# A change to a kernel

A Trainium2 kernel in raw Bass. Each change is traced through the code before it is run; then its result is given, and at the end why.

## The inputs

From the reference program:

~~~python
kernel_name = 'mk_early_fusion_d2_tok_img512_r4_8cd5a3'
~~~

The reference program's inputs, by name, type and shape:

~~~text
x: float32 [16, 112, 112, 3]
txt: float32 [16, 77, 128]
L0_tok_conv_w: float32 [16, 16, 15, 128]
L0_tok_conv_b: float32 [128]
L0_tok_gamma: float32 [128]
L0_tok_beta: float32 [128]
L0_tok_dense_w: float32 [128, 128]
L0_tok_dense_b: float32 [128]
L0_attn_in_proj_w: float32 [384, 128]
L0_attn_in_proj_b: float32 [384]
L0_attn_out_proj_w: float32 [128, 128]
L0_attn_out_proj_b: float32 [128]
L0_attn_t: float32 [8]
L0_ffn_Wr: float32 [128, 4]
L0_ffn_br: float32 [4]
L0_ffn_Wgate: float32 [4, 128, 4]
L0_ffn_bgate: float32 [4, 4]
L0_ffn_W1: float32 [16, 128, 512]
L0_ffn_W3: float32 [16, 128, 512]
L0_ffn_W2: float32 [16, 512, 128]
L1_attn_Wx0: float32 [128, 1280]
L1_attn_Wh0: float32 [256, 1280]
L1_attn_b0: float32 [1280]
L1_attn_Wx1: float32 [256, 1280]
L1_attn_Wh1: float32 [256, 1280]
L1_attn_b1: float32 [1280]
L1_attn_Wfc: float32 [256, 128]
L1_attn_bfc: float32 [128]
L1_ffn_W1: float32 [8, 128, 256]
L1_ffn_b1: float32 [8, 256]
L1_ffn_W2: float32 [8, 256, 128]
L1_ffn_b2: float32 [8, 128]
L1_ffn_Wg: float32 [128, 8]
L1_ffn_bg: float32 [8]
~~~

## The kernel

This version passes the check below. Parts that the changes do not touch are left out, as marked.

~~~python
import math
from contextlib import ExitStack
import concourse.bass as bass
from concourse import mybir
F32 = mybir.dt.float32
F32R = mybir.dt.float32r
BF16 = mybir.dt.bfloat16
F16 = mybir.dt.float16
I32 = mybir.dt.int32
ALU = mybir.AluOpType
ACT = mybir.ActivationFunctionType
AX = mybir.AxisListType.X
P = 128
BATCH, SIDE, COLORS = 16, 112, 3
# ... lines 15 to 19 left out
SEQ = PATCHES + WORDS
TOKENS = SEQ * BATCH
NBLK = 4
BLK = TOKENS // NBLK
TILES = TOKENS // SEQ
D = 128
# ... lines 26 to 40 left out
KH = RH // P
# ... lines 42 to 49 left out
H_SCALE = 1024.0
W_SCALE = 64.0
ROUND = 4
LAG = 3
HID_SCALE = 4.0
# ... lines 55 to 63 left out
NT1 = (TOKENS + E1 * (P - 1)) // P
XR = XW2 // 2 + 8
F_ROW = 2 * F0
X1_LOADS = (0, 1, 3, 7, 12, 17, NT1)
CONV_B, GAMMA, BETA, DENSE_B, OUT_B, FC_B, QKV_B = 0, 1, 2, 3, 4, 5, 6
FB1 = QKV_B + 6
NCOLS = FB1 + E1 * C1
C_ID, C_DIST, C_SEL = 0, P, P + SEQ
# ... lines 72 to 77 left out
def build(nc, taps_in, patches_in, txt_in, cols_in, const_in, dense_in, qkvw_in, outw_in, heads_in, w0_in,
# ... lines 79 to 83 left out
    with ExitStack() as ctx:
# ... lines 85 to 94 left out
        def sg(name):
            if name not in sems:
                sems[name] = ctx.enter_context(nc.semaphore(name))
            return sems[name]
# ... lines 99 to 105 left out
        bank = [b[:, :] for b in low_banks] + [quad[:, i, :] for i in range(4)]
        stream = sb("stream", [P, TOKENS])
        xn = sb("xn", [P, TOKENS])
        mean_mat = sb("mean_mat", [P, P])
        cols = sb("cols", [P, NCOLS])
        const = sb("const", [P, NCONST])
        eps = sb("eps", [P, 3])
        half_mean = sb("half_mean", [P, 2, 32])
        spread_row = sb("spread_row", [P, 2, P])
        warm = sb("warm", [P, 1])
        one = sb("one", [P, 1])
        ident = const[:, C_ID:C_ID + P]
# ... lines 118 to 128 left out
            def view(words, parts=P):
                a = over[0:parts, at[0]:at[0] + words]
                at[0] += words
                assert at[0] <= end, (at[0], end)
                return a
            return view, at
        view, at = region(0)
        sq = view(NBLK * BLK).rearrange("p (u n) -> p u n", u=NBLK)
# ... lines 137 to 144 left out
        view, at = region(LOADED)
# ... lines 146 to 148 left out
        view, at = region(STAGE + 2 * W0, LOADED)
# ... lines 150 to 160 left out
        view, at = region(STAGE)
# ... lines 162 to 188 left out
        view, at = region(REC_AT + 4 * W0, X16_AT)
        tile_hot = view(COMBOS * NT // 2, SEQ).bitcast(F16).rearrange("p (c n) -> p c n", c=COMBOS)
        view, at = region(PAIR_AT)
# ... lines 192 to 194 left out
        view, at = region(PAIR_AT)
# ... lines 196 to 205 left out
        view, at = region(0, POST, post)
        hist = view(KH * TOKENS).rearrange("p (t n) -> p t n", t=SEQ)
# ... lines 208 to 221 left out
        fc_w = view(KH * D).rearrange("p (k n) -> p k n", k=KH)
# ... lines 223 to 225 left out
        view, at = region(Y_AT, POST, post)
        y_all = view(COMBOS * D, SEQ).rearrange("p (t k d) -> p t k d", k=PICKS, t=TILES)
        mixed = view(TILES * D, SEQ).rearrange("p (t d) -> p t d", t=TILES)
        view, at = region(X16_AT)
        f_raw = view(E1 * F0).rearrange("p (e n) -> p e n", e=E1)
        b2 = view(E1 * F_ROW // 2, 1).bitcast(F16).rearrange("p (e s d) -> p e s d", e=E1, s=F_ROW // D)
# ... lines 232 to 237 stand in the diff
        xrow16 = xrow.rearrange("p t n -> p (t n)").bitcast(F16).rearrange("p (t n) -> p t n", t=TILES)
        xs = view(NT1 * XR).rearrange("p (t n) -> p t n", t=NT1)
        xs16 = xs.rearrange("p t n -> p (t n)").bitcast(F16).rearrange("p (t n) -> p t n", t=NT1)
        ID = D
        PADS = NT1
# ... lines 243 to 245 left out
        view, at = region(REC_AT)
        fc_sb = view(2 * BLK).rearrange("p (u n) -> p u n", u=2)
# ... lines 248 to 256 left out
        expert1_at = view(2 * NT1, 1).bitcast(I32).rearrange("p (a i) -> p a i", a=2)
# ... lines 258 to 260 left out
        y1_sb = view(NT1 * D).rearrange("p (i d) -> p i d", i=NT1)
        assert at[0] <= X16_AT
        view, at = region(0, POST, post)
# ... lines 264 to 269 left out
        def col(i):
            return cols[:, i:i + 1]
        def blk(t, j):
            return t[:, j * BLK:(j + 1) * BLK]
# ... lines 274 to 278 left out
        AGAIN = {"tok": 0, "ln1": 0, "ln2": 0, "ln3": 0, "ln4": 1}
        STAGES = {"tok": 1, "ln1": 2, "ln2": 3, "ln3": 4, "ln4": 5}
        NORM = {"tok": 0, "ln1": 2, "ln2": 2 + NBLK, "ln3": 2 + 2 * NBLK, "ln4": 2 + 3 * NBLK}
        def normed(eng, tag, blocks=NBLK):
            eng.wait_ge(sg("normed"), NORM[tag] + AGAIN[tag] + blocks)
        def norm_pe(pe, tag, src, banks, wait, between=lambda: None):
            n = len(src)
            for j in range(n):
                wait(pe, j)
                pe.matmul(banks[j][:, 0:src[j].shape[1]], mean_mat[:, :], src[j], start=True, stop=True
                          ).then_inc(sg("mean"), 1)
            pe.wait_ge(sg("spread_row"), SPREAD_ROWS)
            for j in range(n):
                variance_of(pe, tag, j, src[j].shape[1] // 2, banks[n])
            between()
            pe.wait_ge(sg("inverted"), STAGES[tag] + AGAIN[tag])
            for j in range(n):
                scale_of(pe, j, src[j].shape[1] // 2, banks[j])
        def variance_of(pe, tag, j, width, out):
            pe.wait_ge(sg("squared"), NORM[tag] + j + 1)
            for h in range(2):
                ins = pe.matmul(out[32 * j:32 * j + 32, 0:width], half_mean[:, h, :],
                                sq[:, j, h * width:(h + 1) * width], start=h == 0, stop=h == 1)
            ins.then_inc(sg("variance"), 1)
        def scale_of(pe, j, width, out):
            part = slice(32 * j, 32 * j + 32)
            for h in range(2):
                ins = pe.matmul(out[:, h * width:(h + 1) * width], spread_row[part, h, :],
                                sq[part, 0, 0:width], start=True, stop=True)
            ins.then_inc(sg("scale_ps"), 1)
        def norm_act(act, tag, dst, banks, e, between=lambda: None):
            n = len(dst)
            act.wait_ge(sg("filled"), 5)
            act.activation(warm[:, :], warm[:, :], ACT.Sqrt)
            for j in range(n):
                act.wait_ge(sg("centred"), NORM[tag] + j + 1)
                act.activation(sq[:, j, 0:dst[j].shape[1]], dst[j], ACT.Square).then_inc(sg("squared"), 1)
            between()
            act.wait_ge(sg("variance"), NORM[tag] + n)
            width = dst[0].shape[1] // 2
            act.activation(sq[0:32 * n, 0, 0:width], banks[n][0:32 * n, 0:width], ACT.Sqrt,
                           bias=eps[0:32 * n, e:e + 1]).then_inc(sg("deviation"), 1)
        def norm_dve(dve, tag, src, dst, banks, between=lambda: None, ahead=lambda: None):
            n = len(dst)
            for j in range(n):
                dve.wait_ge(sg("mean"), NORM[tag] + j + 1)
                dve.tensor_tensor(dst[j], src[j], banks[j][:, 0:src[j].shape[1]], ALU.subtract
                                  ).then_inc(sg("centred"), 1)
            ahead()
            dve.wait_ge(sg("deviation"), STAGES[tag])
            width = dst[0].shape[1] // 2
            dve.reciprocal(sq[0:32 * n, 0, 0:width], sq[0:32 * n, 0, 0:width]).then_inc(sg("inverted"), 1)
            between()
            for j in range(n):
                dve.wait_ge(sg("scale_ps"), NORM[tag] + AGAIN[tag] + j + 1)
                dve.tensor_tensor(dst[j], dst[j], banks[j][:, 0:src[j].shape[1]], ALU.mult).then_inc(sg("normed"), 1)
        xn_blocks = [blk(xn, j) for j in range(NBLK)]
        st_blocks = [blk(stream, j) for j in range(NBLK)]
        conv_blocks = [conv[:, j * EBLK:(j + 1) * EBLK] for j in range(2)]
        emb_blocks = [emb[:, j * EBLK:(j + 1) * EBLK] for j in range(2)]
        PARTS = (slice(0, RCH // 2), slice(RCH // 2, RCH))
# ... lines 340 to 359 left out
        def w_high(act, e):
# ... lines 361 to 363 left out
            act.activation(w_half(e, 0), w_raw(e), ACT.Copy, scale=W_SCALE).then_inc(sg("w_high"), 1)
            if e in LOW_POOL:
                act.activation(w_raw(e), w_raw(e), ACT.Copy, scale=W_SCALE).then_inc(sg("w_scaled"), 1)
        def w_low_pool(pool, e):
            pool.wait_ge(sg("w_scaled"), LOW_POOL.index(e) + 1)
            pool.tensor_tensor(w_half(e, 1), w_raw(e), w_half(e, 0), ALU.subtract).then_inc(sg("w_low"), 1)
        def w_low_dve(dve, e):
            dve.wait_ge(sg("w_high"), e + 1)
            dve.scalar_tensor_tensor(out=w_half(e, 1), in0=w_raw(e), scalar=W_SCALE, in1=w_half(e, 0),
                                     op0=ALU.mult, op1=ALU.subtract).then_inc(sg("w_low_dve"), 1)
# ... lines 374 to 387 left out
        def tok_pool(pool):
            pool.memset(mean_mat[:, :], 1.0 / D).then_inc(sg("filled"), 1)
            pool.memset(eps[:, 0:1], 1e-3).then_inc(sg("filled"), 1)
            pool.memset(eps[:, 1:2], 1e-5).then_inc(sg("filled"), 1)
# ... lines 392 to 396 left out
            pool.memset(warm[:, :], 0.0).then_inc(sg("filled"), 1)
            pool.memset(eps[:, 2:3], 1e-5 / H_SCALE ** 2).then_inc(sg("filled"), 1)
# ... lines 399 to 411 left out
        def tok_pe(pe):
# ... lines 413 to 424 left out
            norm_pe(pe, "tok", conv_blocks, bank[2:6], lambda e, j: e.wait_ge(sg("conv_sb"), j + 1))
# ... lines 426 to 436 left out
        def distance_bias(dve):
# ... lines 438 to 444 left out
            dve.reciprocal(slope[:, 3, :], slope[:, 2, :]).then_inc(sg("slope"), 1)
# ... lines 446 to 451 left out
        def tok_dve(dve):
# ... lines 453 to 467 left out
            dve.tensor_copy(const16[:, K_ID:K_ID + P], ident).then_inc(sg("const16"), 1)
# ... lines 469 to 581 left out
        def att_act(act):
# ... lines 583 to 586 left out
            def step(m, u):
# ... lines 588 to 592 left out
                if here(m, 3, BATCH + 2):
                    for a in range(2):
# ... lines 595 to 597 left out
                        act.activation(attT[:, a].rearrange("p j k -> p (j k)"), bank[2 + a][0:SEQ, 0:HALF * SEQ],
                                       ACT.Copy).then_inc(sg(f"turned{a}"), 1)
                if here(m, 0, BATCH - 1):
# ... lines 601 to 603 left out
                    for w in range(4):
                        ins = act.activation(qk[:, u % 2, w, :], bank[0][:, w * SEQ:(w + 1) * SEQ], ACT.Identity,
                                             bias=col(QKV_B + w))
# ... lines 607 to 617 left out
        def att_dve(dve):
            norm_dve(dve, "ln1", [st_blocks[j] for j in WORDS_FIRST], [xn_blocks[j] for j in WORDS_FIRST], bank)
            dve.wait_ge(sg("decay"), 1)
            def step(m, u):
# ... lines 622 to 637 left out
                if here(m, 2, BATCH + 1):
# ... lines 639 to 642 left out
                    dve.reciprocal(srec[:, v, :], ssum[:, v, :]).then_inc(sg("srec"), 1)
# ... lines 644 to 649 left out
            for j in range(NBLK):
                dve.wait_ge(sg("projected"), j + 1)
                dve.scalar_tensor_tensor(out=st_blocks[j], in0=bank[2 + j][:, 0:BLK], scalar=col(OUT_B),
                                         in1=st_blocks[j], op0=ALU.add, op1=ALU.add).then_inc(sg("attended"), 1)
# ... lines 654 to 666 left out
        HALF_BLK = BLK // 2
# ... lines 668 to 674 left out
        AFTER = {"taken": 1, "logit_shift": 2, "expert_f": 3, "place": 4, "expert_at": 5, "src_row": 6, "dst_row": 7,
# ... lines 676 to 689 left out
        def ffn_sp(sp):
# ... lines 691 to 706 left out
            for w in range(7):
                if w == 0:
                    sp.wait_ge(sg("inverted"), STAGES["ln2"])
                    sp.wait_ge(sg("scale_ps"), NORM["ln2"] + NBLK)
# ... lines 711 to 720 left out
        def ffn_pool(pool):
            for e in LOW_POOL[3:]:
                w_low_pool(pool, e)
            for c in range(COMBOS // 2):
                if c == 0:
                    pool.wait_ge(sg("route_dve"), AFTER["place"])
# ... lines 727 to 740 left out
            pool.wait_ge(sg("route_dve"), AFTER["src_row"])
            for i in range(LOOK):
                fetch(i)
            pool.wait_ge(sg("route_dve"), AFTER["dst_row"])
# ... lines 745 to 751 left out
        def ffn_pe(pe):
            norm_pe(pe, "ln2", st_blocks, bank, lambda e, j: e.wait_ge(sg("attended"), j + 1))
# ... lines 754 to 765 left out
            pe.wait_ge(sg("route_dve"), AFTER["taken"])
# ... lines 767 to 773 left out
            pe.wait_ge(sg("route_dve"), AFTER["expert_f"])
            pe.transpose(EXPERT[0:1, 0:SEQ], expert_f[:, 1:2], ident[0:SEQ, 0:SEQ]).then_inc(sg("route_pe"), 1)
# ... lines 776 to 790 left out
            def expert_of(i):
                return nc.values_load(expert_at[0:1, i:i + 1], engines=(mybir.EngineType.PE,), min_val=0,
                                      max_val=(E0 - 1) * 2 * W0,
                                      skip_runtime_bounds_check_because="expert_f is the minimum with the last expert")
# ... lines 795 to 816 left out
            pe.wait_ge(sg("route_dve"), AFTER["expert_at"])
            pe.wait_ge(sg("w_low"), len(LOW_POOL))
            pe.wait_ge(sg("w_low_dve"), len(LOW_DVE) - len(LATE))
            at_of = {0: expert_of(0)}
            for i in range(PE_AHEAD):
                turn(i)
            pe.wait_ge(sg("route_dve"), AFTER["dst_row"])
# ... lines 824 to 847 left out
            pe.wait_ge(sg("bias"), 1)
            for t in range(TILES):
# ... lines 850 to 857 left out
                if t >= QUARTER and t % QUARTER == 1:
                    centre_pe(j - 1, j).then_inc(sg("mean"), 1)
            centre_pe(NBLK - 1, NBLK, slice(0, HALF_BLK))
            centre_pe(NBLK - 1, NBLK + 1, slice(HALF_BLK, BLK)).then_inc(sg("mean"), 1)
            variance_of(pe, "ln3", NBLK - 2, HALF_BLK, LN3_ROWS)
            variance_of(pe, "ln3", NBLK - 1, HALF_BLK, LN3_ROWS)
            pe.wait_ge(sg("inverted"), STAGES["ln3"])
            pe.wait_ge(sg("centred"), LN3 + 1)
            pe.matmul(LN3_BANK[0][:, FIRST_COLS], spread_row[0:32, 0, :], sq[0:32, 0, FIRST_COLS], start=True, stop=True
                      ).then_inc(sg("scale_ps"), 1)
        def rest_of_scales(pe):
            pe.wait_ge(sg("inverted"), STAGES["ln3"] + 1)
            pe.wait_ge(sg("normed"), LN3 + 1)
            pe.matmul(LN3_BANK[0][:, FIRST.stop * BATCH:HALF_BLK], spread_row[0:32, 0, :],
                      sq[0:32, 0, FIRST.stop * BATCH:HALF_BLK], start=True, stop=True)
            pe.matmul(LN3_BANK[0][:, HALF_BLK:BLK], spread_row[0:32, 1, :], sq[0:32, 0, 0:HALF_BLK], start=True, stop=True
                      ).then_inc(sg("scale_ps"), 1)
            for j in range(1, NBLK):
                pe.wait_ge(sg("centred"), LN3 + j + 1)
                scale_of(pe, j, HALF_BLK, LN3_BANK[j])
        def ffn_act(act):
# ... lines 879 to 881 left out
            for j in range(NBLK):
                act.wait_ge(sg("rows_ps"), j + 1)
                act.activation(x16[:, j * QUARTER:(j + 1) * QUARTER, 0, :],
                               bank[ROWS_BANK[j]][0:SEQ, :].rearrange("p (t d) -> p t d", t=QUARTER), ACT.Copy,
                               scale=H_SCALE).then_inc(sg("x16_high"), 1)
            act.wait_ge(sg("route_dve"), AFTER["logit_shift"])
# ... lines 888 to 890 left out
            def turned(i):
# ... lines 892 to 894 left out
                act.activation(xT[:, i % 4, :], T_bank, ACT.Copy).then_inc(sg("xT"), 1)
            def high(i):
# ... lines 897 to 899 left out
                act.activation(hidT[:, i % 2, 0, :], hidT_bank[i % 2], ACT.Copy).then_inc(sg("hid_high"), 1)
# ... lines 901 to 923 left out
            def centred(j):
                act.wait_ge(sg("mean"), LN3 + j + 1)
                act.activation(sq[:, j, 0:BLK], LN3_BANK[j][:, 0:BLK], ACT.Square).then_inc(sg("squared"), 1)
                act.activation(xn_blocks[j], LN3_BANK[j][:, 0:BLK], ACT.Copy).then_inc(sg("centred"), 1)
# ... lines 928 to 939 left out
            act.wait_ge(sg("variance"), LN3 + NBLK)
            act.activation(sq[:, 0, 0:HALF_BLK], LN3_ROWS[:, 0:HALF_BLK], ACT.Sqrt, bias=eps[:, 2:3],
                           scale=1.0 / H_SCALE ** 2).then_inc(sg("deviation"), 1)
        def route(dve):
# ... lines 944 to 950 left out
            dve.wait_ge(sg("route_pe"), AFTER["logits"])
# ... lines 952 to 976 left out
            dve.tensor_tensor(by_expert(taken[:, 0:EW]), per_group(groups(second)[:, :, 0, :]),
                              groups(second)[:, :, 1:, :], ALU.mult).then_inc(sg("route_dve"), 1)
# ... lines 979 to 982 left out
            dve.tensor_tensor(prob, logit0, spread(top_p[:, 0, :]), ALU.subtract).then_inc(sg("route_dve"), 1)
            def rows_low(j):
                dve.wait_ge(sg("x16_high"), j + 1)
                dve.scalar_tensor_tensor(out=x16[:, j * QUARTER:(j + 1) * QUARTER, 1, :],
                                         in0=bank[ROWS_BANK[j]][0:SEQ, :].rearrange("p (t d) -> p t d", t=QUARTER),
                                         scalar=H_SCALE, in1=x16[:, j * QUARTER:(j + 1) * QUARTER, 0, :],
                                         op0=ALU.mult, op1=ALU.subtract).then_inc(sg("x16_low"), 1)
            def tiles(a):
                return tiles_of[:, a, 8:8 + E0]
            dve.wait_ge(sg("route_pe"), AFTER["prefix"])
# ... lines 993 to 1004 left out
            dve.tensor_scalar(expert_f[:, 1:2], expert_f[:, 0:1], float(E0 - 1), float(2 * W0), ALU.min, ALU.mult
                              ).then_inc(sg("route_dve"), 1)
# ... lines 1007 to 1014 left out
            dve.scalar_tensor_tensor(out=place[:, 2, :], in0=place[:, 1, :], scalar=-float(P), in1=place[:, 0, :],
                                     op0=ALU.mult, op1=ALU.add).then_inc(sg("route_dve"), 1)
            dve.wait_ge(sg("route_dve"), AFTER["place"])
# ... lines 1018 to 1026 left out
            dve.wait_ge(sg("route_pe"), AFTER["expert_ps"])
            dve.tensor_copy(expert_at, EXPERT[0:1, 0:NT]).then_inc(sg("route_dve"), 1)
# ... lines 1029 to 1035 left out
            dve.wait_ge(sg("route_pe"), AFTER["table"])
            link(dve, dve.tensor_reduce(src_f, TABLE[:, 0:PICKS * NT].rearrange("p (k i) -> p i k", k=PICKS), AX, ALU.add))
            dve.tensor_scalar(src_row, src_f, -1.0, 0.0, ALU.add, ALU.max).then_inc(sg("route_dve"), 1)
# ... lines 1039 to 1046 left out
            dve.scalar_tensor_tensor(out=dst_row, in0=row_f[:, 0:NT], scalar=-1.0, in1=src_f, op0=ALU.add, op1=ALU.add
                                     ).then_inc(sg("route_dve"), 1)
# ... lines 1049 to 1057 left out
            link(dve, dve.reciprocal(top_p[:, 1, :], top_p[:, 0, :]))
            link(dve, dve.tensor_tensor(pick, pick, spread(top_p[:, 1, :]), ALU.mult))
            picks = pick.rearrange("p (t i) k -> p t i k", t=TILES)
            link(dve, dve.tensor_scalar(picks[:, :, 0, :], picks[:, :, 0, :], 1.0 / (float(GROUPS) ** 0.5 * HID_SCALE * W_SCALE), None,
# ... lines 1062 to 1069 left out
        def ffn_dve(dve):
            norm_dve(dve, "ln2", st_blocks, xn_blocks, bank)
            route(dve)
            def low(i):
                dve.wait_ge(sg("hid_high"), i + 1)
                dve.tensor_tensor(hidT[:, i % 2, 1, :], hidT_bank[i % 2], hidT[:, i % 2, 0, :], ALU.subtract
# ... lines 1076 to 1082 left out
            for i in range(NT + 3):
                if i >= 3:
                    keep(i - 3)
                if i < NT:
# ... lines 1087 to 1090 left out
                    dve.scalar_tensor_tensor(out=hid[:, i % 2, :], in0=bank[2 + i % 2],
                                             scalar=HID_SCALE / (H_SCALE * W_SCALE), in1=silu[:, i % 2, :],
# ... lines 1093 to 1098 left out
                if w is not None:
                    dve.wait_ge(sg("rec_high"), w + 1)
                    for part, scale in REC_PARTS:
                        ins = dve.scalar_tensor_tensor(out=rec_w[:, w, 1, part], in0=rec_raw[:, part], scalar=scale,
                                                       in1=rec_w[:, w, 0, part], op0=ALU.mult, op1=ALU.subtract)
                    ins.then_inc(sg("rec_low"), 1)
            biases(dve)
            for g in range(TILES // 2):
# ... lines 1107 to 1119 left out
                if g >= 2 and g % 2 == 0:
                    j = g // 2 - 1
                    add_rows(dve, st_blocks[j], bank[MIX_BANK[j]][:, 0:BLK], j + 1)
            add_rows(dve, st_blocks[NBLK - 1][:, 0:HALF_BLK], bank[MIX_BANK[NBLK - 1]][:, 0:HALF_BLK], NBLK)
            add_rows(dve, st_blocks[NBLK - 1][:, HALF_BLK:BLK], bank[1][:, 0:HALF_BLK], NBLK + 1)
# ... lines 1125 to 1127 left out
        def biases(dve):
            dve.tensor_tensor(centre, ident, mean_mat[:, :], ALU.subtract).then_inc(sg("bias"), 1)
            dve.wait_ge(sg("recb_in"), 16)
            for s in range(3):
                link(dve, dve.tensor_copy(bias_cast[0:96, :, s, :], bias_raw[0:96]))
                if s < 2:
                    link(dve, dve.tensor_tensor(bias_raw[0:96], bias_raw[0:96], bias_cast[0:96, :, s, :], ALU.subtract))
            for s in range(3):
                dve.tensor_copy(bias_part[32 * s:32 * s + 32], bias_cast[32 * s:32 * s + 32, :, s, :])
            for step in range(PAIR):
                for part, scale in ((slice(0, 2 * KH), H_SCALE * W_SCALE / 2), (slice(2 * KH, GCH), H_SCALE * W_SCALE)):
                    ins = dve.tensor_scalar(
                        bias_sel[0:96, :].rearrange("p (m s b) -> p m s b", m=GCH, s=PAIR)[:, part, step, :],
                        const[0:96, C_SEL:C_SEL + GW].rearrange("p (m b) -> p m b", m=GCH)[:, part],
                        scale, None, ALU.mult)
# ... lines 1143 to 1149 stand in the diff
        def pair_banks(l, q):
            return bank[4 * l + 2 * q], bank[4 * l + 2 * q + 1]
        def wave(eng, both):
            for t in range(2 * BEHIND):
# ... lines 1154 to 1159 left out
        def rec_sp(sp):
            sp.wait_ge(sg("routed"), NBLK + 1)
            sp.dma_start(fc_w, fcw_in).then_inc(sg("fcw_in"), 16)
            sp.dma_start(b2_row, fb2_in.rearrange("(z e) d -> z e d", z=1)).then_inc(sg("fg_in"), 16)
            sp.dma_start(fg_w, fg_in).then_inc(sg("fg_in"), 16)
            sp.dma_start(fg_b, fgb_in.broadcast_to([SEQ, E1])).then_inc(sg("fg_in"), 16)
            for u in range(2):
                half = slice(u * E1 // 2, (u + 1) * E1 // 2)
                sp.dma_start(f_raw[:, half, :], f_in[half].rearrange("e p n -> p e n")).then_inc(sg("f_in"), 16)
        def rec_pool(pool):
            normed(pool, "ln3", 1)
            def load(t, q):
                if here(t, 2 * PAIR, SEQ):
                    pool.wait_ge(sg("pre_y0"), t - 3)
                if isinstance(t, int) and t in (FIRST.stop, FIRST.stop + PAIR):
                    normed(pool, "ln3", 2 if t == FIRST.stop else NBLK + 1)
# ... lines 1176 to 1180 left out
                pool.tensor_tensor(xcur_parts[:, q, :, 1, :], rows, xcur_parts[:, q, :, 0, :], ALU.subtract
                                   ).then_inc(sg("xcur"), PAIR)
            load(0, 0)
            def both(t, u):
                if u % PAIR == 0 and here(t, 0, SEQ - 4):
                    load(t + PAIR, 1 - u // PAIR)
                if here(t, BEHIND + 1, SEQ + BEHIND):
# ... lines 1188 to 1190 left out
                    pool.tensor_copy(hist_k[:, :, bass.ds(t - BEHIND - 1, 1), :].rearrange("p k t b -> p k (t b)"),
                                     hfull[:, 1, v, :].rearrange("p (k b) -> p k b", k=KH)
                                     ).then_inc(sg("hist"), 1)
            for t in range(2 * BEHIND):
                both(t, t % 4)
            with pool.Fori(2, SEQ // 4) as i:
                for u in range(4):
# ... lines 1198 to 1203 stand in the diff
            def chunks(l, q, w, operand, out, which):
                x, y = pair_banks(l, q)
                for m in which:
                    at = (x, m * 64) if m < XCH else (y, (m - XCH) * 64)
# ... lines 1208 to 1214 left out
            BOTH = slice(0, PAIR * 2 * BATCH)
# ... lines 1216 to 1220 left out
                                  "p (a b) -> p a b", b=BATCH), start=True, stop=False, skip_group_check=True)
            def own(l, t, u, states):
                out = slice(u % PAIR * 32, u % PAIR * 32 + 32)
                for which, name in ((IFC, "pre_x"), (OM, "pre_y")):
# ... lines 1225 to 1238 stand in the diff
            start_bias(0, 0)
            pe.wait_ge(sg("xcur"), PAIR)
            chunks(0, 0, WX0, xcur[:, 0], BOTH, IFC).then_inc(sg("pre_x0"), 1)
            chunks(0, 0, WX0, xcur[:, 0], BOTH, OM).then_inc(sg("pre_y0"), 1)
            rest_of_scales(pe)
            def both(t, u):
# ... lines 1245 to 1260 left out
                if here(t, PAIR, SEQ + 1):
                    if odd == 0:
                        if isinstance(t, int) and t in (PAIR, 2 * PAIR):
                            normed(pe, "ln3", t + 1)
                        start_bias(1, 1 - q)
                        if isinstance(t, int) and t == SEQ:
# ... lines 1267 to 1269 left out
                    else:
                        for which, name in ((IFC[1:], "pre_x1"), (OM, "pre_y1")):
                            mm = from_first(q, 1, which)
                            if isinstance(t, int) and t == PAIR + 1:
                                mm.then_inc(sg(name), 1)
# ... lines 1275 to 1282 stand in the diff
            def gates_x(l, n):
                act.wait_ge(sg(f"sum_x{l}"), n)
                act.activation(gates[:, l, 0:3 * SW], pre[:, l, 0:3 * SW], ACT.Tanh, scale=UNSCALE
                               ).then_inc(sg(f"gates{l}"), 1)
            def gate_out(l, n):
                act.wait_ge(sg(f"sum_y{l}"), 2 * n - 1)
                act.activation(gates[:, l, OUT:OUT + SW], pre[:, l, 3 * SW:4 * SW], ACT.Sigmoid, scale=UNSCALE)
            def memory(l, n):
                act.wait_ge(sg(f"sum_y{l}"), 2 * n)
                act.activation(gates[:, l, MEM:MEM + SW], pre[:, l, 4 * SW:5 * SW], ACT.Tanh, scale=UNSCALE
                               ).then_inc(sg(f"tanh_c{l}"), 1)
            def cell_of(l, n):
                act.wait_ge(sg(f"cell{l}"), n)
                act.activation(tanh_c[:, l], gates[:, l, CELL:CELL + SW], ACT.Tanh, scale=0.5).then_inc(sg(f"tanh_c{l}"), 1)
            def both(t, u):
                for l, n, there in ((0, t + 1, here(t, 0, SEQ - 1)),
                                    (1, t - BEHIND + 1, here(t, BEHIND, SEQ + BEHIND - 1))):
                    if there:
                        gates_x(l, n)
# ... lines 1302 to 1318 stand in the diff
                dve.wait_ge(sg("centred"), LN3 + j + 1)
                dve.wait_ge(sg("scale_ps"), LN3 + n + 1)
                dve.tensor_tensor(xn_blocks[j][:, cols_of], xn_blocks[j][:, cols_of], LN3_BANK[j][:, cols_of], ALU.mult
                                  ).then_inc(sg("normed"), 1)
            for l in range(2):
                dve.memset(gates[:, l, CELL:CELL + SW], 0.0).then_inc(sg("cell_zero"), 1)
            dve.wait_ge(sg("cell_zero"), 2)
            dve.wait_ge(sg("deviation"), STAGES["ln3"])
            dve.reciprocal(sq[:, 0, FIRST_COLS], sq[:, 0, FIRST_COLS]).then_inc(sg("inverted"), 1)
            apply(0)
            rest = slice(FIRST.stop * BATCH, HALF_BLK)
            dve.reciprocal(sq[:, 0, rest], sq[:, 0, rest]).then_inc(sg("inverted"), 1)
# ... lines 1331 to 1338 left out
            def products(l, n):
                dve.wait_ge(sg(f"gates{l}"), n)
                dve.scalar_tensor_tensor(out=prod[:, l], in0=gates[:, l, 0:2 * SW], scalar=1.0,
                                         in1=gates[:, l, CAND:CAND + 2 * SW], op0=ALU.add, op1=ALU.mult
                                         ).then_inc(sg(f"part{l}"), 1)
            def new_cell(l, n):
                dve.wait_ge(sg(f"part{l}"), n * 3 - 2)
# ... lines 1346 to 1350 left out
            def new_state(l, n, u):
                if l == 1 and isinstance(n, int) and n > SEQ - 6:
                    dve.wait_ge(sg("hist"), n - 4)
                dve.wait_ge(sg(f"tanh_c{l}"), 2 * n - 1)
                dve.scalar_tensor_tensor(out=out_h[:, l], in0=gates[:, l, OUT:OUT + SW], scalar=H_SCALE,
                                         in1=tanh_c[:, l], op0=ALU.mult, op1=ALU.mult).then_inc(sg(f"part{l}"), 1)
            def store_state(l, n, u):
                dve.wait_ge(sg(f"part{l}"), n * 3 - 1)
# ... lines 1359 to 1363 left out
                dve.scalar_tensor_tensor(out=high, in0=mem, scalar=H_SCALE, in1=scaled, op0=ALU.mult, op1=ALU.add)
                dve.scalar_tensor_tensor(out=full, in0=mem, scalar=H_SCALE, in1=scaled, op0=ALU.mult, op1=ALU.add
                                         ).then_inc(sg(f"part{l}"), 1)
            def store_low(l, n, u):
                dve.wait_ge(sg(f"part{l}"), n * 3)
                dve.tensor_tensor(pair_of(l, u)[:, :, 1, :], hfull[:, l, u, :].rearrange("p (k b) -> p k b", k=KH),
                                  pair_of(l, u)[:, :, 0, :], ALU.subtract).then_inc(sg(f"state{l}"), 1)
            def both(t, u):
# ... lines 1372 to 1377 left out
                if first_layer:
                    sum_part(0, n0, u, "x")
                if ending:
                    store_state(1, n1 - 1, v)
                if first_layer:
# ... lines 1383 to 1388 stand in the diff
                    sum_part(0, n0, u, "y", KH, KH)
                    new_state(0, n0, u)
                if second_layer:
                    sum_part(1, n1, u, "x")
                if first_layer:
# ... lines 1394 to 1397 left out
                    store_low(0, n0, u)
                if isinstance(t, int) and t < NBLK:
                    apply(t + 1)
                if second_layer:
                    products(1, n1)
# ... lines 1403 to 1412 stand in the diff
        T1_banks = [bank[b].bitcast(F16)[:, 0:XW2] for b in (0, 1)]
        up1_banks = [bank[b][:, 0:H1] for b in (2, 3)]
        y1_banks = [bank[b][:, 0:2 * D].rearrange("p (s d) -> p s d", s=2) for b in (4, 5)]
        OUT1_BANK = (6, 7, 0, 1)
        TURN_AHEAD1, DOWN_LAG1 = 2, 2
        x1_load = [next(g for g in range(len(X1_LOADS) - 1) if i < X1_LOADS[g + 1]) for i in range(NT1)]
        def last_sp(sp):
# ... lines 1420 to 1429 left out
            sp.wait_ge(sg("y1_out"), 16 * NT1)
            for j in range(NBLK):
                sp.dma_start(y1[:, j * QUARTER:(j + 1) * QUARTER, :],
                             y1_dram[j * BLK:(j + 1) * BLK, :].rearrange("(p t) d -> p t d", p=SEQ)
                             ).then_inc(sg(f"y1_in{j}"), 16)
            for j in range(NBLK):
                sp.wait_ge(sg("final"), j + 1)
                sp.dma_start(blk(out, j), st_blocks[j]).then_inc(sg("out"), 16)
            sp.wait_ge(sg("out"), NBLK * 16)
        def last_pool(pool):
            pool.wait_ge(sg("centred"), NORM["ln4"] + NBLK)
# ... lines 1441 to 1448 left out
            pool.wait_ge(sg("route_dve"), AFTER["slot"])
            for t in range(TILES):
# ... lines 1451 to 1454 left out
                if t == TILES // 2 - 1:
                    pool.memset(warm[:, :], 0.0).then_inc(sg("numbers"), 1)
            for i in range(NT1):
                pool.wait_ge(sg("y_sb"), NT + i + 1)
                pool.indirect_dma_start(y1_dram, bass.IndirectOffsetOnAxis(
                    xs[:, i, ID:ID + 1].bitcast(mybir.dt.uint32), 0), y1_sb[:, i, :], None).then_inc(sg("y1_out"), 16)
        KEPT = 44
        def keep_clock(pe, out, n):
            for _ in range(n):
# ... lines 1464 to 1471 stand in the diff
                mm = pe.matmul(bank[7][0:SEQ, t * E1:(t + 1) * E1], xn[:, t * SEQ:(t + 1) * SEQ], fg_w,
                               start=True, stop=True)
                if t % 2 == 1 and t < TILES - 2:
                    keep_clock(pe, bank[6], 1)
            mm.then_inc(sg("f_logits"), 1)
            def rows_of(j):
                for t in range(j * QUARTER, (j + 1) * QUARTER):
                    mm = pe.transpose(bank[ROWS1_BANK[j]][0:SEQ, t % QUARTER * D:(t % QUARTER + 1) * D],
                                      xn[:, t * SEQ:(t + 1) * SEQ], ident)
# ... lines 1481 to 1483 left out
            pe.wait_ge(sg("route_dve"), AFTER["taken1"])
# ... lines 1485 to 1493 left out
            pe.wait_ge(sg("route_dve"), AFTER["expert1_f"])
            for a in range(2):
                mm = pe.transpose(EXPERT1[0:1, a * SEQ:(a + 1) * SEQ], expert1_f[:, 1 + a:2 + a], ident[0:SEQ, 0:SEQ])
# ... lines 1497 to 1504 left out
            def expert_of(i):
                return nc.values_load(expert1_at[0:1, 0, i:i + 1], engines=(mybir.EngineType.PE,), min_val=0,
                                      max_val=(E1 - 1) * F_ROW,
                                      skip_runtime_bounds_check_because="expert1_f is the minimum with the last expert")
# ... lines 1509 to 1520 left out
            def down(i, r):
# ... lines 1522 to 1526 left out
                for c in range(C1):
                    hh, hl = (hid1T[:, i % 3, s, c * P:(c + 1) * P] for s in range(2))
                    both = weights[:, :, H1 + c * P:H1 + (c + 1) * P]
                    pe.matmul(y_bank, hh, both, start=c == 0, stop=False, skip_group_check=True)
                    pe.matmul(y_bank[:, 0], hl, both[:, 0], start=False, stop=False, skip_group_check=True)
# ... lines 1532 to 1545 stand in the diff
                if i + TURN_AHEAD1 < NT1:
                    turn(i + TURN_AHEAD1)
                if i < NT1:
                    up(i, at_of[i])
                if i >= DOWN_LAG1:
                    down(i - DOWN_LAG1, at_of[i - DOWN_LAG1])
            for t in range(TILES):
# ... lines 1553 to 1555 left out
                mm = pe.transpose(bank[OUT1_BANK[j]][:, t % QUARTER * SEQ:(t % QUARTER + 1) * SEQ], y1[:, t, :],
                                  ident[0:SEQ, 0:SEQ])
# ... lines 1558 to 1560 left out
        def f_high(act, e):
            act.activation(fw[:, e * F_ROW:e * F_ROW + F0], f_raw[:, e, :], ACT.Copy, scale=W_SCALE
                           ).then_inc(sg("f_high"), 1)
        def f_low(dve, e):
            dve.wait_ge(sg("f_high"), e + 2)
            high = fw[:, e * F_ROW:e * F_ROW + F0]
            dve.scalar_tensor_tensor(out=fw[:, e * F_ROW + F0:(e + 1) * F_ROW], in0=f_raw[:, e, :], scalar=W_SCALE,
                                     in1=high, op0=ALU.mult, op1=ALU.subtract).then_inc(sg("f_low"), 1)
        def b2_low(dve):
            dve.wait_ge(sg("f_high"), 1)
            dve.scalar_tensor_tensor(out=b2[:, :, 1, :], in0=b2_row, scalar=HID_SCALE * W_SCALE, in1=b2[:, :, 0, :],
                                     op0=ALU.mult, op1=ALU.subtract).then_inc(sg("f_low"), 1)
            dve.tensor_scalar(f_bias, cols[:, FB1:FB1 + E1 * C1], HID_SCALE, None, ALU.mult).then_inc(sg("f_bias"), 1)
        def last_act(act):
            def first_halves():
# ... lines 1576 to 1582 stand in the diff
            for j in range(NBLK):
                act.wait_ge(sg("rows_ps"), NBLK + j + 1)
                act.activation(xrow16[:, j * QUARTER:(j + 1) * QUARTER, 0:D],
                               bank[ROWS1_BANK[j]][0:SEQ, :].rearrange("p (t d) -> p t d", t=QUARTER), ACT.Copy,
                               scale=H_SCALE).then_inc(sg("x16_high"), 1)
            def turned(i):
# ... lines 1589 to 1591 left out
                act.activation(x1T[:, i % 4, :], T1_banks[i % 2], ACT.Copy).then_inc(sg("xT"), 1)
# ... lines 1593 to 1596 left out
            act.wait_ge(sg("route_dve"), AFTER["expert1"])
# ... lines 1598 to 1600 left out
            for i in range(NT1):
                if i + TURN_AHEAD1 < NT1:
# ... lines 1603 to 1607 left out
                for c in range(C1):
                    ins = act.activation(hid1[:, i % 2, c * P:(c + 1) * P], up1_banks[i % 2][:, c * P:(c + 1) * P], ACT.Relu,
                                         bias=f_bias[:, bass.ds(r + c, 1)], scale=HID_SCALE / (H_SCALE * W_SCALE))
                ins.then_inc(sg("f_relu"), 1)
                act.wait_ge(sg("f_relu"), i + 1)
                if i >= 3:
                    act.wait_ge(sg("y_ps"), NT + i - 2)
                act.activation(hid1T[:, i % 3, 0, :], hid1[:, i % 2, :], ACT.Copy).then_inc(sg("f_hid_high"), 1)
        def last_dve(dve):
            def first_halves():
# ... lines 1618 to 1624 stand in the diff
                return tiles1[:, a, 8:8 + E1]
            def rows_low(j):
                dve.wait_ge(sg("x16_high"), NBLK + j + 1)
                dve.scalar_tensor_tensor(out=xrow16[:, j * QUARTER:(j + 1) * QUARTER, D:2 * D],
                                         in0=bank[ROWS1_BANK[j]][0:SEQ, :].rearrange("p (t d) -> p t d", t=QUARTER),
                                         scalar=H_SCALE, in1=xrow16[:, j * QUARTER:(j + 1) * QUARTER, 0:D],
                                         op0=ALU.mult, op1=ALU.subtract).then_inc(sg("x16_low"), 1)
# ... lines 1632 to 1635 left out
            dve.wait_ge(sg("fg_in"), 48)
# ... lines 1637 to 1644 left out
            dve.tensor_tensor(taken_tiles, chosen, spread(best[:, 1]), ALU.is_equal).then_inc(sg("route_dve"), 1)
            rows_low(0)
            rows_low(1)
            dve.wait_ge(sg("route_pe"), AFTER["prefix1"])
            link(dve, dve.tensor_scalar(tiles(5), PREFIX1[0:SEQ, EW1:EW1 + E1], 1.0 / P, 0.5 - 0.5 / P, ALU.mult, ALU.add))
            link(dve, dve.tensor_scalar(tiles(0), tiles(5), WHOLE, WHOLE, ALU.add, ALU.subtract))
            for a in range(3):
                link(dve, dve.tensor_tensor(tiles(a + 1), tiles(a), tiles1[:, a, 8 - (1 << a):8 - (1 << a) + E1], ALU.add))
            link(dve, dve.tensor_tensor(tiles(5), tiles(3), tiles(0), ALU.subtract))
# ... lines 1654 to 1659 left out
            dve.tensor_copy(slot, slot_f).then_inc(sg("route_dve"), 1)
# ... lines 1661 to 1663 left out
            dve.tensor_scalar(expert1_f[:, 2:3], expert1_f[:, 0:1], float(E1 - 1), float(C1), ALU.min, ALU.mult
                              ).then_inc(sg("route_dve"), 1)
            rows_low(2)
            rows_low(3)
            dve.wait_ge(sg("route_pe"), AFTER["expert1_ps"])
            dve.tensor_copy(expert1_at, EXPERT1[0:1, 0:2 * SEQ].rearrange("p (a i) -> p a i", a=2)[:, :, 0:NT1]
                            ).then_inc(sg("route_dve"), 1)
            for e in range(LOW_AHEAD, E1):
                f_low(dve, e)
            def low(i):
# ... lines 1674 to 1676 left out
                dve.tensor_tensor(hid1T[:, i % 3, 1, :], hid1[:, i % 2, :], hid1T[:, i % 3, 0, :], ALU.subtract
# ... lines 1678 to 1682 left out
            for i in range(NT1 + DOWN_LAG1):
                if i >= DOWN_LAG1:
                    keep(i - DOWN_LAG1)
                if i < NT1:
                    low(i)
            for j in range(NBLK):
                dve.wait_ge(sg("out_ps"), j + 1)
                rows = st_blocks[j].rearrange("d (p t) -> d t p", t=QUARTER)
                dve.scalar_tensor_tensor(out=rows, in0=bank[OUT1_BANK[j]][:, 0:BLK].rearrange("d (t p) -> d t p", t=QUARTER),
                                         scalar=1.0 / (HID_SCALE * W_SCALE), in1=rows, op0=ALU.mult, op1=ALU.add
# ... lines 1693 to 1793 left out
~~~

## The check

Each version is built for the chip and then run in the instruction-level simulator with its race detector on. The run must end, and the outputs must be finite and agree with the reference within bounds. A version can fail by a data race, a semaphore race, a deadlock, NaN or inf, wrong values, a read of memory that it has not written, or a refusal by the build. The simulator fills memory that was never written with NaN and refuses most reads of bytes that still belong to an earlier tile.

## Change 1, to the kernel above

~~~diff
--- before.py
+++ after.py
@@ -232,6 +232,7 @@
         b2_row = view(E1 * D, 1).rearrange("p (e d) -> p e d", e=E1)
         f_bias = view(E1 * C1)
         ones = view(P // 2, 1).bitcast(F16)
+        centre1 = view(P)
         view, at = region(Y_AT, POST, post)
         fw = view(E1 * F_ROW // 2).bitcast(F16)
         xrow = view(TILES * XR, SEQ).rearrange("p (t n) -> p t n", t=TILES)
@@ -1143,7 +1144,13 @@
                 ins.then_inc(sg("bias"), 1)
         BEHIND = 2 * PAIR
         FC_BANK = (2, 3, 0, 1)
-        FC_AFTER = {SEQ - 1: ((0, 0),), SEQ + 1: ((0, 1),), SEQ + 2: ((1, 0), (1, 1)), SEQ + 3: ((2, 0), (2, 1))}
+        LN4_BANKS = [bank[i] for i in (*FC_BANK, 4)]
+        FC_AFTER = {SEQ - 1: ((0, 0),), SEQ: ((0, 1),), SEQ + 1: ((1, 0),), SEQ + 2: ((1, 1), (2, 0)),
+                    SEQ + 3: ((2, 1), (3, 0)), SEQ + 4: ((3, 1),)}
+        SPLIT = SEQ - 4
+        FC_PARTS = [(j, slice(0, BLK)) for j in range(NBLK - 1)]
+        FC_PARTS += [(NBLK - 1, slice(0, SPLIT * BATCH - (NBLK - 1) * BLK)),
+                     (NBLK - 1, slice(SPLIT * BATCH - (NBLK - 1) * BLK, BLK))]
         CAND, CELL, OUT, MEM = 2 * SW, 3 * SW, 4 * SW, 5 * SW
         xn_steps = xn[:, :].rearrange("p (t b) -> p t b", b=BATCH)
         hist_k = hist.rearrange("p t n -> p (t n)").rearrange("p (k t b) -> p k t b", k=KH, b=BATCH)
@@ -1198,6 +1205,22 @@
                     both(i * 4 + u, u)
             for t in range(SEQ // 4 * 4, SEQ + BEHIND + 1):
                 both(t, t % 4)
+        def connected(act, n):
+            j, part = FC_PARTS[n]
+            act.wait_ge(sg("fc"), n + 1)
+            if n >= 2:
+                act.wait_ge(sg("recurred"), min(n, NBLK - 1) - 1)
+            act.activation(fc_sb[:, j % 2, part], bank[FC_BANK[j]][:, part], ACT.Identity, bias=col(FC_B),
+                           scale=1.0 / H_SCALE).then_inc(sg("fc_sb"), 1)
+        def add_connected(dve, n):
+            j, part = FC_PARTS[n]
+            dve.wait_ge(sg("fc_sb"), n + 1)
+            dve.tensor_tensor(st_blocks[j][:, part], st_blocks[j][:, part], fc_sb[:, j % 2, part], ALU.add
+                              ).then_inc(sg("recurred"), 1)
+        def centre1_pe(pe, j):
+            pe.wait_ge(sg("centre1"), 1)
+            pe.wait_ge(sg("recurred"), j + 1 if j < NBLK - 1 else len(FC_PARTS))
+            pe.matmul(LN4_BANKS[j][:, 0:BLK], centre1, st_blocks[j], start=True, stop=True).then_inc(sg("mean"), 1)
         def rec_pe(pe):
             pe.wait_ge(sg("bias"), PAIR + 1)
             pe.wait_ge(sg("rec_low"), 7)
@@ -1225,14 +1248,15 @@
                     for k in range(KH):
                         mm = chunks(l, u // PAIR, (WH0, WH1)[l] + k, states[k], out, which)
                     mm.then_inc(sg(f"{name}{l}"), 1)
-            def connect(j, k):
+            def connect(n, k):
+                j, part = FC_PARTS[n]
                 if k == 0:
                     pe.wait_ge(sg("fcw_in"), 16)
-                    pe.wait_ge(sg("hist"), ((j + 1) * BLK + BATCH - 1) // BATCH)
+                    pe.wait_ge(sg("hist"), (j * BLK + part.stop + BATCH - 1) // BATCH)
                     pe.wait_ge(sg("sum_x0"), SEQ - 2 if j < 2 else SEQ)
                     pe.wait_ge(sg("sum_y0"), 2 * (SEQ - 2 if j < 2 else SEQ))
-                mm = pe.matmul(bank[FC_BANK[j]][:, 0:BLK], fc_w[:, k, :],
-                               blk(hist_k[:, k].rearrange("p t b -> p (t b)"), j),
+                mm = pe.matmul(bank[FC_BANK[j]][:, part], fc_w[:, k, :],
+                               blk(hist_k[:, k].rearrange("p t b -> p (t b)"), j)[:, part],
                                start=(k == 0), stop=(k == KH - 1))
                 if k == KH - 1:
                     mm.then_inc(sg("fc"), 1)
@@ -1275,8 +1299,9 @@
                 for j, k in FC_AFTER.get(t, ()) if isinstance(t, int) else ():
                     connect(j, k)
             wave(pe, both)
+            centre1_pe(pe, 0)
             for k in range(KH):
-                connect(NBLK - 1, k)
+                connect(NBLK, k)
         UNSCALE = 1.0 / (H_SCALE * W_SCALE)
         def rec_act(act):
             act.activation(warm[:, :], warm[:, :], ACT.Sigmoid)
@@ -1302,17 +1327,15 @@
                         gate_out(l, n)
                         cell_of(l, n)
                         memory(l, n)
+                if isinstance(t, int) and t in (SEQ + 2, SEQ + 3):
+                    connected(act, t - SEQ - 2)
             wave(act, both)
-            for j in range(NBLK):
-                if j == NBLK - 1:
-                    act.wait_ge(sg("fg_in"), 48)
-                    act.activation(b2[:, :, 0, :], b2_row, ACT.Copy, scale=HID_SCALE * W_SCALE
-                                   ).then_inc(sg("f_high"), 1)
-                act.wait_ge(sg("fc"), j + 1)
-                if j >= 2:
-                    act.wait_ge(sg("recurred"), j - 1)
-                act.activation(fc_sb[:, j % 2], bank[FC_BANK[j]][:, 0:BLK], ACT.Identity, bias=col(FC_B),
-                               scale=1.0 / H_SCALE).then_inc(sg("fc_sb"), 1)
+            connected(act, 2)
+            connected(act, 3)
+            act.wait_ge(sg("fg_in"), 48)
+            act.activation(b2[:, :, 0, :], b2_row, ACT.Copy, scale=HID_SCALE * W_SCALE
+                           ).then_inc(sg("f_high"), 1)
+            connected(act, 4)
         def rec_dve(dve):
             def apply(n):
                 j, cols_of = (0, FIRST_COLS) if n == 0 else (0, REST_COLS) if n == 1 else (n - 1, slice(0, BLK))
@@ -1383,6 +1406,10 @@
                     sum_part(0, n0, u, "y", 0, KH)
                 if ending:
                     store_low(1, n1 - 1, v)
+                if isinstance(t, int) and t == SEQ + 2:
+                    dve.tensor_tensor(centre1, ident, mean_mat[:, :], ALU.subtract).then_inc(sg("centre1"), 1)
+                if isinstance(t, int) and t in (SEQ + 3, SEQ + 4):
+                    add_connected(dve, t - SEQ - 3)
                 if first_layer:
                     products(0, n0)
                     new_cell(0, n0)
@@ -1403,10 +1430,8 @@
                     new_cell(1, n1)
                     sum_part(1, n1, u, "y", KH, KH)
             wave(dve, both)
-            for j in range(NBLK):
-                dve.wait_ge(sg("fc_sb"), j + 1)
-                dve.tensor_tensor(st_blocks[j], st_blocks[j], fc_sb[:, j % 2], ALU.add).then_inc(sg("recurred"), 1)
-        LN4_BANKS = [bank[i] for i in (*FC_BANK, 4)]
+            for n in range(2, len(FC_PARTS)):
+                add_connected(dve, n)
         ROWS1_BANK = (5, 6, 2, 3)
         PREFIX1, EXPERT1 = bank[4], bank[0]
         EW1 = TILES * E1
@@ -1464,8 +1489,15 @@
                 pe.matmul(out[:, 0:4 * P], ident16, ident16.rearrange("p (z n) -> p z n", z=1).broadcast_to([P, 4, P]),
                           start=True, stop=True, skip_group_check=True)
         def last_pe(pe):
-            norm_pe(pe, "ln4", st_blocks, LN4_BANKS, lambda e, j: e.wait_ge(sg("recurred"), j + 1),
-                    lambda: keep_clock(pe, bank[6], 8))
+            for j in range(1, NBLK):
+                centre1_pe(pe, j)
+            for j in range(NBLK):
+                variance_of(pe, "ln4", j, HALF_BLK, LN4_BANKS[NBLK])
+            keep_clock(pe, bank[6], 8)
+            pe.wait_ge(sg("inverted"), STAGES["ln4"] + AGAIN["ln4"])
+            for j in range(NBLK):
+                pe.wait_ge(sg("centred"), NORM["ln4"] + j + 1)
+                scale_of(pe, j, HALF_BLK, LN4_BANKS[j])
             pe.wait_ge(sg("fg_in"), 48)
             for t in range(TILES):
                 normed(pe, "ln4", t * NBLK // TILES + 1)
@@ -1532,14 +1564,14 @@
                 bias = b2.rearrange("p e s d -> p (e s d)")[0:1, bass.ds(r, F_ROW)].rearrange("p (s d) -> p s d", s=F_ROW // D)
                 pe.matmul(y_bank, ones[0:1, :], bias[:, 0:2], start=False, stop=True,
                           skip_group_check=True).then_inc(sg("y_ps"), 1)
+            pe.wait_ge(sg("route_dve"), AFTER["expert1"])
+            at_of = [expert_of(i) for i in range(NT1)]
             pe.wait_ge(sg("numbers"), NUMBERS + 5)
             keep_clock(pe, bank[7], KEPT)
-            pe.wait_ge(sg("route_dve"), AFTER["expert1"])
             pe.wait_ge(sg("f_low"), E1 + 1)
             pe.wait_ge(sg("numbers"), NUMBERS + 4)
             pe.wait_ge(sg("x16_high"), NBLK + NBLK)
             pe.wait_ge(sg("x16_low"), NBLK + NBLK)
-            at_of = [expert_of(i) for i in range(NT1)]
             for i in range(NT1 + DOWN_LAG1):
                 for k in range(TURN_AHEAD1) if i == 0 else ():
                     turn(k)
@@ -1576,7 +1608,24 @@
                 act.wait_ge(sg("f_in"), 32)
                 for e in range(LOW_FIRST):
                     f_high(act, e)
-            norm_act(act, "ln4", xn_blocks, LN4_BANKS, 1, first_halves)
+            def squared(j):
+                act.wait_ge(sg("mean"), NORM["ln4"] + j + 1)
+                act.activation(sq[:, j, 0:BLK], LN4_BANKS[j][:, 0:BLK], ACT.Square).then_inc(sg("squared"), 1)
+            def centred(j):
+                act.activation(xn_blocks[j], LN4_BANKS[j][:, 0:BLK], ACT.Copy).then_inc(sg("centred"), 1)
+            act.activation(warm[:, :], warm[:, :], ACT.Sqrt)
+            squared(0)
+            centred(0)
+            squared(1)
+            centred(1)
+            squared(2)
+            squared(3)
+            centred(2)
+            first_halves()
+            act.wait_ge(sg("variance"), NORM["ln4"] + NBLK)
+            act.activation(sq[:, 0, 0:HALF_BLK], LN4_BANKS[NBLK][:, 0:HALF_BLK], ACT.Sqrt, bias=eps[:, 1:2]
+                           ).then_inc(sg("deviation"), 1)
+            centred(3)
             for e in range(LOW_FIRST, E1):
                 f_high(act, e)
             act.activation(warm[:, :], warm[:, :], ACT.Relu)
@@ -1618,7 +1667,12 @@
                 b2_low(dve)
                 dve.memset(tiles1, 0.0)
                 link(dve, dve.memset(taken1[:, EW1:EW1 + E1], 0.0))
-            norm_dve(dve, "ln4", st_blocks, xn_blocks, LN4_BANKS, ahead=first_halves)
+            first_halves()
+            dve.wait_ge(sg("deviation"), STAGES["ln4"])
+            dve.reciprocal(sq[:, 0, 0:HALF_BLK], sq[:, 0, 0:HALF_BLK]).then_inc(sg("inverted"), 1)
+            for j in range(NBLK):
+                dve.wait_ge(sg("scale_ps"), NORM["ln4"] + AGAIN["ln4"] + j + 1)
+                dve.tensor_tensor(xn_blocks[j], xn_blocks[j], LN4_BANKS[j][:, 0:BLK], ALU.mult).then_inc(sg("normed"), 1)
             def spread(v):
                 return v.rearrange("p (t z) -> p t z", z=1).broadcast_to([SEQ, TILES, E1])
             def tiles(a):
~~~

### Trace

1. Hunks in order.
 - `centre1 = view(P)` is added in the X16_AT region.
 - `LN4_BANKS` moves up. `FC_AFTER` is re-spread over t = SEQ-1..SEQ+4. `FC_PARTS` has five pieces, and pieces 3 and 4 both carry j = 3.
 - New `connected` (ACT), `add_connected` (DVE) and `centre1_pe` (PE).
 - `connect(n, k)` works per piece. After the wave PE runs `centre1_pe(pe, 0)`, then `connect(NBLK, k)`.
 - ACT runs pieces 0 and 1 at t = SEQ+2 and SEQ+3, the rest after the wave.
 - DVE writes `centre1` at SEQ+2, adds pieces 0 and 1 at SEQ+3 and SEQ+4, the rest after.
 - ln4 is rebuilt on PE, ACT and DVE, centring by matmul with `centre1`.
 - `expert_of` loads move ahead of `keep_clock`.

2. Sizes of the pieces. BLK = TOKENS // 4 = 4·SEQ columns. `SPLIT * BATCH - 3 * BLK` = 16·SEQ - 64 - 12·SEQ = BLK - 64. Piece 3 is therefore columns 0..BLK-65 of block 3, and piece 4 is the last 64 columns. The hist wait for piece 3 is (3·BLK + BLK - 64 + 15)//16 = SEQ-4; for piece 4 it is SEQ. Every column is covered once.

3. Does the new FC schedule hang? The wave's tail is `range(SEQ // 4 * 4, SEQ + BEHIND + 1)`. `u // PAIR` picks one of two bank pairs from u in 0..3, so PAIR = 2 and BEHIND = 4; the last t is SEQ+4 and all six `FC_AFTER` keys occur. With two k values (the two-entry tuples imply KH = 2), piece 0 ends at t = SEQ, piece 1 at SEQ+2, piece 2 at SEQ+3, piece 3 at SEQ+4. Pool copies hist index t-5 at trip t, so hist = SEQ-4 arrives from trip SEQ, before PE asks at SEQ+3. ACT's `connected(act, 0)` at SEQ+2 needs fc >= 1 from PE trip SEQ; DVE's `add_connected(dve, 0)` at SEQ+3 needs fc_sb >= 1 from the end of ACT trip SEQ+2. Each need points backwards, so no cycle appears.

4. fc_sb slots. Piece 2 reuses slot 0 and waits recurred >= 1; piece 3 uses slot 1 and waits recurred >= min(3,3)-1 = 2; piece 4 uses other columns of slot 1 and also waits 2. The reuse is closed. `fc_sb` is now written at SEQ+2, inside the wave; what else occupies the start of REC_AT is in left-out lines, so this stays unsettled and carries no verdict.

5. Bank sharing of the FC pieces. `FC_BANK = (2, 3, 0, 1)`, so pieces 3 and 4 both land in bank 1. PE's `start=(k == 0)` for piece 4 clears the bank's written bits, but the Trainium skill's PSUM page says only bits are cleared, not data; piece 3 is complete by then. Piece 3's values survive that clear.

6. Can PE write piece 4 into bank 1 while ACT reads piece 3 out of bank 1? The reader is `act.activation(fc_sb[:, j % 2, part], bank[FC_BANK[j]][:, part], ...)` with n = 3, after `fc >= 4` and `recurred >= 2`. The writer is `pe.matmul(bank[FC_BANK[j]][:, part], ...)` with n = 4. Before the writer PE passes:
 - its own wave, ending with `connect(3, 1)`, which supplies fc = 4;
 - `centre1_pe(pe, 0)`: centre1 >= 1 and recurred >= 1, which is piece 0's add;
 - `connect(4, 0)`: fcw_in >= 16, hist >= SEQ, sum_x0 >= SEQ, sum_y0 >= 2·SEQ.
 None is incremented after ACT's read of piece 3. That read raises fc_sb to 4; only DVE waits for it, giving recurred = 4, which PE first needs at `centre1_pe(pe, 3)` (5), after piece 4.

7. Does hist >= SEQ order it indirectly? The last hist copy is Pool's at t = SEQ+4 and copies the layer-1 state. DVE's trip SEQ+4 calls `store_state(1, ...)` first and only then `add_connected(dve, 1)`, which supplies recurred = 2. ACT's piece 3 needs that second event, Pool the earlier state; neither reaches the other. After recurred = 2, ACT reads bank 1 just as Pool finishes the copy and PE starts piece 4, so overlap is also likely in time.

8. Do disjoint columns save it? The Trainium skill's PSUM page says a TensorE write and a ScalarE read in the same bank and quadrant at once raise the collision error even at disjoint columns, and that guarding must be by bank and quadrant. Both accesses span all 128 partitions. Surrounding code respects this: `rest_of_scales` waits `normed` LN3+1 before writing further columns of a bank DVE reads. Piece 4 has no such wait. This is an unordered bank conflict.

9. centre1. Its writer is DVE at SEQ+2, from `ident` and `mean_mat`; `centre1_pe` waits centre1 >= 1. Both SBUF inputs are 128-partition tiles, legal for VectorE. The bytes past `ones` belong to a partly hidden region; that is not decided here.

10. Rebuilt ln4. `centre1_pe` writes banks 2, 3, 0, 1 after recurred 1, 2, 3 and 5, each behind the ACT read of that bank. `squared` waits mean; `scale_of` waits centred j+1 on ACT and inverted 5+1 = 6, which DVE's single reciprocal supplies after ln3's two. Sqrt writes `sq[:, 0]` only after all four variances. DVE's multiply waits scale_ps. `eps` was already waited on by the earlier norms. These close.

11. Moved `expert_of` loads keep `AFTER["expert1"]` directly in front, so the table is written before the register reads.

12. Weighing: slots, counts and ln4 order hold. The fault met first is bank 1: PE's piece 4 matmul against ACT's read of piece 3, with no printed wait joining them. Forecast: the race detector should report a PSUM bank conflict near the end of the recurrence.

Verdict before the run: it fails with a data race (chance of passing: 23 in 100).

### Result

The version failed with a data race.

~~~text
PsumBankConflict: PSUM bank conflict (core 0): Activation READ(bank1) and the earlier PE WRITE(bank1) both use PSUM bank 1, partitions 0-31, and nothing orders them: the earlier instruction is PE instruction #16297 and engine Activation is only synchronized with PE instructions through #16294.
Prior Instruction I-9878 :  PE Matmult out=[dt.float32@bank1_set+440:[[512, 128], [1, 64]]] in=[dt.float32@post_62_set+3968:[[24576, 128], [1, 64]], dt.float32@post_62_set+6368:[[24576, 128], [1, 128]]] start_tensor_calc=False stop_tensor_calc=True tile_size=(128, 128) tile_position=(0, 0)  update:S[fc]++1
Current Instruction I-12956 : ACT Activation wait:S[recurred]>=2 out=[dt.float32@area_63_set+2520:[[22752, 128], [1, 440]]] in=[dt.float32@bank1_set:[[512, 128], [1, 440]], dt.float32@cols_52_set+5:[[28, 128], [1, 1]], 0.0009765625, 0] func=ActivationFunctionType.Identity  update:S[fc_sb]++1
~~~

## Trying a fix

Step 6 found this. PE Matmult I-9878, at bank1_set+440, is the last column group, `connect(NBLK, 1)`. Activation I-12956, reading 440 columns from bank1_set, is `connected(act, 3)`. PE must wait for that read, signalled by `fc_sb` reaching 4, before `connect(NBLK, 0)` writes.

~~~diff
--- before.py
+++ after.py
@@ -1301,4 +1301,5 @@
             wave(pe, both)
             centre1_pe(pe, 0)
+            pe.wait_ge(sg("fc_sb"), NBLK)
             for k in range(KH):
                 connect(NBLK, k)
~~~

The fourth `fc_sb` increment completes with ACT's read of piece 3, so both matmuls of piece 4 then follow it. That read needs only `fc` 4 and `recurred` 2, both supplied without piece 4, so no cycle arises. Pieces 0 to 2 use separate banks. Remaining risks are the partly hidden lifetimes around `fc_sb` and `centre1`, and a second fault in the rebuilt ln4; its printed waits close, so passing is likely. Chance of passing: 84 in 100.

The patched version passed the check.

The run confirms that ordering piece 4's matmuls after ACT's read of piece 3 clears the conflict, and that no deadlock follows; the patched version was not run on a chip. The patch cures the fault. The wait in PE is one of two possible orders: making ACT wait for `fc` 5 before it reads piece 3 would also order the two accesses (not run). The patch gives up the overlap of piece 4's matmuls with that read and keeps the rest of the change. No other printed place needs the same mend. `fc_sb` and `centre1` still rest on partly left-out placements.

## Why change 1 failed

The deciding rule comes from the Trainium skill's PSUM page: two engines on one bank and quadrant must be ordered even at disjoint columns.

Before the change, block 3 had one FC matmul group in bank 1. The next PE write there was ln4's mean matmul, which waited for `recurred` 4 and so for ACT's read and DVE's add.

On a chip, overlap would raise `PSUM_COLLISION` and can corrupt the read (not run).

The trace in hindsight. Step 6 decided it, and step 8 supplied the rule. The sizes recount: the read is 440 columns and the write 64, so BLK is 504 and SEQ 126, as step 2's formulas give. The hist, fc, recurred and inverted counts of steps 2, 3, 4 and 10 also hold. Step 7 leans partly on left-out Pool lines, and its "likely in time" is an estimate. Steps 4 and 9 left the placement of `fc_sb` and `centre1` open. The repair alters neither, and the patched version passes the check, so the simulator raises no objection to them.

To carry over. When a change splits one PSUM result into column pieces that are written and evacuated separately, check that each piece's TensorE write is ordered, before or after, against every other engine's read of another piece in the same bank and quadrant, since disjoint columns do not protect it.
